# A change to a kernel

A Trainium2 kernel in raw Bass. Each change is traced through the code before it is run; then its result is given, and at the end why.

## The inputs

From the reference program:

~~~python
kernel_name = 'mk_xattn_ffn_d4_seqx_r8_99d41a'
~~~

The reference program's inputs, by name, type and shape:

~~~text
x: float32 [64, 64, 128]
ctx_1024: float32 [64, 64, 128]
mask_BxS2_bk0: bool [64, 64]
L0_xattn_Wq: float32 [128, 8]
L0_xattn_bq: float32 [8]
L0_xattn_Wout: float32 [128, 128]
L0_xattn_bout: float32 [128]
L0_ffn_Wr: float32 [128, 8]
L0_ffn_W1: float32 [8, 128, 512]
L0_ffn_W2: float32 [8, 512, 128]
L1_xattn_ifgate_w: float32 [16, 384]
L1_xattn_ifgate_b: float32 [16]
L1_xattn_outnorm_w: float32 [128]
L1_ffn_router_w: float32 [8, 128]
L1_ffn_router_b: float32 [8]
L1_ffn_lang_w: float32 [4, 128]
L1_ffn_lang_b: float32 [4]
L1_ffn_w1: float32 [8, 128, 512]
L1_ffn_b1: float32 [8, 512]
L1_ffn_w2: float32 [8, 512, 128]
L1_ffn_b2: float32 [8, 128]
L2_xattn_Wq: float32 [128, 128]
L2_xattn_bq: float32 [128]
L2_xattn_Wk: float32 [128, 128]
L2_xattn_bk: float32 [128]
L2_xattn_Wv: float32 [128, 128]
L2_xattn_bv: float32 [128]
L2_xattn_Wo: float32 [128, 128]
L2_xattn_bo: float32 [128]
L2_ffn_gate_w: float32 [16, 128]
L2_ffn_Wg: float32 [16, 512, 128]
L2_ffn_Wu: float32 [16, 512, 128]
L2_ffn_Wd: float32 [16, 128, 512]
L2_ffn_Sg: float32 [256, 128]
L2_ffn_Su: float32 [256, 128]
L2_ffn_Sd: float32 [128, 256]
L3_xattn_q_w: float32 [128, 128]
L3_xattn_q_b: float32 [128]
L3_xattn_kv_w: float32 [128, 256]
L3_xattn_kv_b: float32 [256]
L3_xattn_proj_w: float32 [128, 128]
L3_xattn_proj_b: float32 [128]
L3_ffn_rw1: float32 [128, 512]
L3_ffn_rb1: float32 [512]
L3_ffn_rw2: float32 [512, 8]
L3_ffn_rb2: float32 [8]
L3_ffn_W1: float32 [8, 128, 512]
L3_ffn_b1: float32 [8, 512]
L3_ffn_W2: float32 [8, 512, 128]
L3_ffn_b2: float32 [8, 128]
~~~

## The kernel

This version passes the check below. Parts that the changes do not touch are left out, as marked.

~~~python
from contextlib import ExitStack
import concourse.bass as bass
from concourse import mybir
STAGES = 8
ALU = mybir.AluOpType
ACT = mybir.ActivationFunctionType
F32 = mybir.dt.float32
I32 = mybir.dt.int32
U8 = mybir.dt.uint8
BF16 = mybir.dt.bfloat16
AX = mybir.AxisListType
P = 128
B, S, D = 64, 64, 128
T = B * S
NT = T // P
CH = 512
NC = T // CH
TPC = CH // P
FF = 512
# ... lines 20 to 24 left out
SEG_RING = 16
CODE0 = 63
XROW = 144
GROW = D + 2
class Kernel:
    def __init__(self, nc, ctx, dram):
# ... lines 31 to 37 left out
        self.ident = self.sb("ident", [P, P])
        self.spare = self.sb("spare", [1, 1])
        self.ones = self.sb("ones", [P, P])
        self.psum = ctx.enter_context(nc.psum_tensor("psum", [P, 8 * CH], F32))
        self.bank = [self.psum[:, i * CH:(i + 1) * CH] for i in range(8)]
    def sb(self, name, shape, dt=F32):
        return self.ctx.enter_context(self.nc.sbuf_tensor(name, shape, dt))
    def sem(self, name):
        self.sems.append(self.nc.alloc_semaphore(name=name))
        return self.sems[-1]
# ... lines 48 to 58 left out
        self.eng, self.sem, self.n = eng, sem, 0
# ... lines 60 to 67 left out
def load_inputs(k):
# ... lines 69 to 72 left out
    k.zeros = k.sb("zeros", [P, XROW])
# ... lines 74 to 78 left out
    with nc.Block() as block:
# ... lines 80 to 100 left out
        def _(pool):
            nc.gpsimd.memset(k.zeros[:], 0.0).then_inc(filled, 1)
            nc.gpsimd.memset(k.ones[:], 1.0)
            nc.gpsimd.memset(k.ident[:], 0.0).then_inc(filled, 1)
# ... lines 105 to 115 left out
class Weights:
# ... lines 117 to 120 left out
    def sb(self, name, shape, dt=F32):
        return self.st.enter_context(self.k.nc.sbuf_tensor(f"{self.tag}_{name}", shape, dt))
# ... lines 123 to 207 left out
class ContextOfMasked:
# ... lines 209 to 221 left out
    def tensor_first(self, pe):
        k, w, nc = self.k, self.w, self.k.nc
        pe.wait_ge(w.loaded, w.TOTAL)
        nc.tensor.transpose(k.bank[6][:, 0:P], w.w[:, 2, :], k.ident[:]).then_inc(self.wv_turned, 1)
# ... lines 226 to 253 left out
    def scalar_first(self, act):
# ... lines 255 to 258 left out
        nc.scalar.copy(w.wv_turned[:], k.bank[6][:, 0:P]).then_inc(self.wv_copied, 1)
        for c in range(self.EARLY):
            self.copy_key(act, c)
    def scalar_rest(self, act):
        k, w, nc = self.k, self.w, self.k.nc
        act.wait_ge(self.wvo_done, 1)
        nc.scalar.copy(w.wvo[:], k.bank[6][:, P:2 * P]).then_inc(self.wvo_copied, 1)
# ... lines 266 to 268 left out
        for c in range(NC):
            act.wait_ge(self.v_done, c + 1)
            nc.scalar.copy(flat(w.vo[:, c * TPC:(c + 1) * TPC, :]), k.bank[4 + c % 2][:]).then_inc(self.v_out, 1)
        act.wait_ge(self.row_made, 3)
        nc.scalar.copy(w.row[:], w.row_f[:]).then_inc(self.row_cast, 1)
# ... lines 274 to 282 left out
class ChoiceWeights(Weights):
    TOTAL, NX, W, SS = 64, 16, 32, 2
# ... lines 285 to 298 left out
class HeadsWeights(Weights):
    TOTAL, PARITIES, COLS = 144, 2, 9
    VW = PARITIES * COLS
    VB = 8 * VW
# ... lines 303 to 322 left out
class ContextOfHeads:
# ... lines 324 to 347 left out
    def scalar_clear(self, act, c):
        zeros = self.k.zeros[:, 0:self.w.VB].rearrange("p (o c w) -> p o c w", o=1, w=self.w.VW)
        self.k.nc.scalar.copy(self.w.vb[:, self.sequences(c)], zeros.broadcast_to((P, self.BC, 8, self.w.VW))).then_inc(self.cleared, 1)
# ... lines 351 to 372 left out
class RouterWeights(Weights):
    TOTAL, W = 64, 32
# ... lines 375 to 387 left out
def layer_norm(k, n, w):
# ... lines 389 to 394 left out
    with ExitStack() as st:
# ... lines 396 to 401 left out
        with nc.Block() as block:
            @block.vector
            def _(dve):
# ... lines 405 to 426 left out
                def copy(g):
                    dve.wait_ge(turned, g + 1)
                    nc.vector.tensor_copy(k.xnT[:, g * CH:(g + 1) * CH], k.bank[g][:]).then_inc(copied["dve"], 1)
# ... lines 430 to 460 left out
            def _(act):
# ... lines 462 to 464 left out
                def copy(g):
                    act.wait_ge(turned, g + 1)
                    nc.scalar.copy(k.xnT[:, g * CH:(g + 1) * CH], k.bank[g][:]).then_inc(copied["act"], 1)
# ... lines 468 to 476 left out
def autocorrelation_attention(k, weights):
    nc = k.nc
    DH, TOP, W = 8, 11, 32
# ... lines 480 to 482 left out
    with ExitStack() as st:
        def sb(name, shape, dt=F32):
            return st.enter_context(nc.sbuf_tensor(f"a0_{name}", shape, dt))
        def sem(name):
            return k.sem(f"a0_{name}")
# ... lines 488 to 506 left out
        with nc.Block() as block:
            @block.sync
            def _(sp):
# ... lines 510 to 512 left out
                sp.dma_start(skew[:], bass.AP(d_gram.tensor, 0, [[P + 1, S], [1, S]])).then_inc(sk, 16)
# ... lines 514 to 516 left out
                sp.dma_start(circ[:], bass.AP(d_w.tensor, 0, [[P - 1, S], [1, S]])).then_inc(ci, 16)
# ... lines 518 to 573 left out
            def _(act):
# ... lines 575 to 579 left out
                nc.scalar.copy(v[:].rearrange("m (c f) -> m c f", c=4),
                               k.psum[0:S, 0:4 * CH].rearrange("m (c f) -> m c f", c=4)[:, :, 0:P]).then_inc(vc, 1)
# ... lines 582 to 584 left out
                nc.scalar.copy(wroll[:].rearrange("m e n -> m (e n)"), k.bank[7][0:S, 0:2 * D]).then_inc(wrc, 1)
                act.wait_ge(yd, 1)
                nc.scalar.copy(y[:].rearrange("p t n -> p (t n)"), k.bank[4][:, 0:2 * D]).then_inc(yc, 1)
                k.load_root_table()
            @block.vector
            def _(dve):
# ... lines 591 to 614 left out
                for g in range(NC):
                    dve.wait_ge(om, g + 1)
                    xs = flat(k.x[:, g * TPC:(g + 1) * TPC, :])
                    nc.vector.tensor_tensor(xs, k.bank[g % 4][:], xs, ALU.add).then_inc(xa, 1)
                    dve.wait_ge(xa, g + 1)
                    for t in range(TPC):
                        tile_stats(k, g * TPC + t)
# ... lines 622 to 666 left out
def bc(ap, shape, axis):
    names = list("abcd"[:len(ap.shape)])
    if axis == len(names):
        src = " ".join(names[:-1]) + f" ({names[-1]} o)"
    else:
        src = " ".join(names[:axis]) + f" (o {names[axis]}) " + " ".join(names[axis + 1:])
    out = names[:axis] + ["o"] + names[axis:]
    return ap.rearrange(f"{src} -> {' '.join(out)}", o=1).broadcast_to(shape)
# ... lines 675 to 680 left out
def route(k, st, m, weights, beside=None):
    nc, tag = k.nc, m.tag
    def sb(name, shape, dt=F32):
        return st.enter_context(nc.sbuf_tensor(f"{tag}_{name}", shape, dt))
    SH = (P, NT, NE)
    GR = 8
    N, W = m.parts, 32
# ... lines 688 to 693 left out
    m.src = sb("src", [P, m.cols], I32) if m.choices == 2 else m.dst
    m.expert, m.code = sb("expert", [1, N], I32), sb("code", [1, N], I32)
    m.mine = sb("mine", [P, N])
    with ExitStack() as tmp:
        def tb(name, shape, dt=F32):
            return tmp.enter_context(nc.sbuf_tensor(f"{tag}_{name}", shape, dt))
# ... lines 700 to 706 left out
        begun, below = tb("begun", [P, 4, N]), tb("below", [P, N])
        tile_f, tile_no = tb("tile_f", [1, N]), tb("tile_no", [1, 2, N], I32)
        slot, sloti, sloti2 = tb("slot", [P, 2, NT]), tb("sloti", [P, 2, NT], I32), tb("sloti2", [P, 2, NT], I32)
# ... lines 710 to 727 left out
        with nc.Block() as block:
            @block.sync
            def _(sp):
                for dst, src in weights:
                    sp.dma_start(dst, src).then_inc(wl, 16)
# ... lines 733 to 735 left out
            def _(dve):
                step = Steps(dve, steps)
                TT, TS, RED = nc.vector.tensor_tensor, nc.vector.tensor_scalar, nc.vector.tensor_reduce
                def pick(src, best, onehot):
                    step(RED(best, src, AX.X, ALU.max))
                    step(TT(t1[:], src, bc(best, SH, 2), ALU.is_equal))
# ... lines 742 to 787 left out
                for c, hot in enumerate((oh1, oh2)[:m.choices]):
                    step(TT(t1[:], hot[:], slotv[:].rearrange("p e j -> p j e"), ALU.mult))
                    step(RED(slot[:, c, :], t1[:], AX.X, ALU.add))
                n = m.choices
                step(nc.vector.tensor_copy(sloti[:, 0:n], slot[:, 0:n]))
# ... lines 793 to 799 left out
                def begin_parts():
                    dve.wait_ge(rows_turned, 2)
                    late_step(nc.vector.tensor_copy(part_cols[:].rearrange("p a b -> p (a b)"), k.bank[7][:, 0:2 * P]))
                    TS(begun[:], k.part_no[:, :, 0:N], part_cols[:, 0, 0:1], None, ALU.is_ge).then_inc(parts_begun, 1)
                def finish_parts():
                    dve.wait_ge(parts_found, 1)
                    expert, upto, off_at, from_ = [k.bank[7][:, b * N:(b + 1) * N] for b in (0, 2, 3, 1)]
                    TT(m.mine[:], k.slot_at[:, 0:N], from_, ALU.is_ge).then_inc(late, 1)
                    TT(below[:], k.slot_at[:, 0:N], upto, ALU.is_lt).then_inc(late, 1)
                    TT(tile_f[:], k.iota_f[0:1, 0:N], off_at[0:1], ALU.subtract).then_inc(late, 1)
# ... lines 810 to 836 left out
                if m.choices == 2:
                    late_step(TS(choice_i[:], ti[:], 1, None, ALU.bitwise_and))
                    TS(m.src[:], m.dst[:], 1, None, ALU.arith_shift_right)
# ... lines 840 to 861 left out
            def _(pe):
# ... lines 863 to 871 left out
                for i in range(2):
                    nc.tensor.transpose(k.bank[7][:, i * P:(i + 1) * P], part_rows[:, i, :], k.ident[:]).then_inc(rows_turned, 1)
                for g in range(NG):
# ... lines 875 to 878 left out
                                                start=at == 0, stop=at == NT * m.choices - 1)
                    last.then_inc(one_used, 1)
                    if g == TURN + 1:
                        pe.wait_ge(parts_begun, 1)
                        nc.tensor.matmul(k.bank[7][:, 0:4 * N], part_cols[:, 1, :], flat(begun[:]), start=True, stop=True).then_inc(parts_found, 1)
                    if g == NG - 2 and m.b1 is not None:
                        pe.wait_ge(wl, 16 * len(weights))
                        nc.tensor.transpose(k.bank[0][:, 0:NE * HS], m.b1_rows[:], k.ident[0:NE * HS, 0:NE * HS]).then_inc(b1_turned, 1)
                if beside is not None:
                    beside.tensor_last(pe)
def count_any(m):
    return 13
def experts(k, m, out=None):
    nc, tag = k.nc, m.tag
    M, N = m.packed, m.parts
    RX, RY, RT = 28, SEG_RING, 4
    LATE = NE - 1
    BH, BY = (k.bank[4], k.bank[5]), (k.bank[6], k.bank[7])
    with ExitStack() as st:
        def sb(name, shape, dt=F32):
            return st.enter_context(nc.sbuf_tensor(f"{tag}_{name}", shape, dt))
        xs = sb("xs", [P, RX, GROW])
        slot_gate, part_gate = sb("slot_gate", [P, RY]), sb("part_gate", [P, RT])
        xsT = sb("xsT", [P, RT, P])
        w1e = sb("w1e", [P, RT, FF])
        hpre = sb("hpre", [P, 2, HS, P]) if m.b1 is not None else None
        hT = sb("hT", [P, RT, HS, P])
        y = sb("y", [P, RY, D])
# ... lines 907 to 915 stand in the diff
        second, whole, pool_added, stored = [k.sem(f"{tag}_{s}") for s in ("second_added", "first_added", "first_added_by_pool", "out_stored")]
        QUARTER = TP * m.choices * D
        results = [(m.w1, m.w2)[q // 2][:, q % 2 * QUARTER:(q % 2 + 1) * QUARTER].rearrange("p (j c d) -> p j c d", j=TP, c=m.choices)
                   for q in range(PARTS)]
        def tiles(q):
            return slice(q * TP, (q + 1) * TP)
        def code_of(eng, n):
            code = eng.value_load(m.code[0:1, n:n + 1], min_val=0, max_val=(NE - 1) * FF + RY - 1)
            return eng.snap(code & ((NE - 1) * FF)), eng.snap(code & (RY - 1))
        def last_part(t):
            return min(t + LATE, N - 1)
        def landed(eng, sems, t):
            eng.wait_ge(sems[t % len(sems)], 16 * (t // len(sems) + 1))
        def add(eng, c, q):
            eng.wait_ge(back[q], 16)
            return eng.tensor_tensor(k.x[:, tiles(q), :], results[q][:, :, c, :], k.x[:, tiles(q), :], ALU.add)
        def wait_whole(eng, q):
            eng.wait_ge((whole, pool_added)[q % 2], q // 2 + 1)
        with nc.Block() as block:
            @block.sync
            def _(sp):
                sp.wait_ge(w_copied, N)
                for u in range(RY):
                    sp.wait_ge(scattered[u], 16 * len(range(u, M, RY)))
                rows = k.d_y[0:m.choices * T, :].rearrange("(p j c) d -> p j c d", j=NT, c=m.choices)
                for q in range(PARTS):
                    sp.dma_start(results[q], rows[:, tiles(q)]).then_inc(back[q], 16)
                if out is not None:
                    for q in range(PARTS):
                        wait_whole(sp, q)
                        sp.dma_start(out[:, tiles(q), :], k.x[:, tiles(q), :]).then_inc(stored, 16)
                    sp.wait_ge(stored, 16 * PARTS)
            @block.gpsimd
            def _(pool):
                def gather(t):
                    nc.gpsimd.indirect_dma_start(xs[:, t % RX, :], None, k.d_xn,
                                                 bass.IndirectOffsetOnAxis(m.src[:, t:t + 1], 0)).then_inc(gathered[t % RX], 16)
                def scatter(t):
                    nc.gpsimd.indirect_dma_start(k.d_y, bass.IndirectOffsetOnAxis(m.dst[:, t:t + 1], 0),
                                                 y[:, t % RY, :], None).then_inc(scattered[t % RY], 16)
                for t in range(RX):
                    gather(t)
                for t in range(M):
                    if t + RX < M:
                        pool.wait_ge(x_turned, t + 1)
                        pool.wait_ge(gate_kept, t + 1)
                        gather(t + RX)
                    pool.wait_ge(y_ready, last_part(t) + 1)
                    scatter(t)
                nc.gpsimd.drain()
                for q in range(1, PARTS, 2):
                    if m.choices == 2:
                        pool.wait_ge(second, q + 1)
                    add(nc.gpsimd, 0, q).then_inc(pool_added, 1)
            @block.tensor
            def _(pe):
                def expert_of(n):
                    return pe.value_load(m.expert[0:1, n:n + 1], min_val=0, max_val=(NE - 1) * FF)
                def turn_x(g):
                    if g >= RY // TPC:
                        pe.wait_ge(x_copied, last_part(g * TPC + TPC - 1 - RY) + 1)
                    for t in range(g * TPC, (g + 1) * TPC):
                        landed(pe, gathered, t)
                        nc.tensor.transpose(k.psum[:, t % RY * P:(t % RY + 1) * P], xs[:, t % RX, 0:D], k.ident[:]).then_inc(x_turned, 1)
                def up_proj(n):
                    u = n % RT
                    pe.wait_ge(w_copied, n + 1)
                    pe.wait_ge(x_copied, n + 1)
                    wait(pe, up_read, n - 1)
                    for s in range(HS):
                        last = nc.tensor.matmul(BH[n % 2][:, s * P:(s + 1) * P], w1e[:, u, s * P:(s + 1) * P],
                                                xsT[:, u, :], start=True, stop=True)
                    last.then_inc(up, 1)
                def down_proj(n, e):
                    pe.wait_ge(activated, n + 1)
                    wait(pe, y_ready, n - 1)
                    for s in range(HS):
# ... lines 993 to 1016 stand in the diff
                    wait(act, down, n - RT + 1)
                    if m.b1 is None:
                        act.wait_ge(up, n + 1)
                        src = BH[n % 2][:]
                    else:
# ... lines 1022 to 1038 stand in the diff
            @block.vector
            def _(dve):
                codes = {}
                def bias(n):
                    dve.wait_ge(up, n + 1)
                    wait(dve, activated, n - 1)
                    nc.vector.tensor_tensor(hpre[:, n % 2], BH[n % 2][:].rearrange("p (s t) -> p s t", s=HS),
                                            bc(m.b1[:, bass.ds(codes[n][0] >> 7, HS)], (P, HS, P), 2), ALU.add).then_inc(biased, 1)
                def keep_gate(t):
                    landed(dve, gathered, t)
                    wait(dve, part_gated, last_part(t - RY) + 1 if t >= RY else 0)
                    row, at = xs[:, t % RX], slot_gate[:, t % RY:t % RY + 1]
                    if m.choices == 1:
                        nc.vector.tensor_scalar(at, row[:, D:D + 1], 1.0, None, ALU.mult).then_inc(gate_kept, 1)
                    else:
                        nc.vector.scalar_tensor_tensor(out=at, in0=row[:, D + 1:D + 2], scalar=m.second[:, t:t + 1],
                                                       in1=row[:, D:D + 1], op0=ALU.mult, op1=ALU.add).then_inc(gate_kept, 1)
                def gate_part(n):
                    dve.wait_ge(gate_kept, min(n, M - 1) + 1)
                    wait(dve, y_ready, n - RT + 1)
                    nc.vector.tensor_tensor(part_gate[:, n % RT:n % RT + 1], slot_gate[:, bass.ds(codes[n][1], 1)], m.mine[:, n:n + 1],
                                            ALU.mult).then_inc(part_gated, 1)
                def clear_y(t):
                    if t >= RY:
                        landed(dve, scattered, t - RY)
                    nc.vector.memset(y[:, t % RY, :], 0.0).then_inc(y_cleared, 1)
                def add_part(n):
                    e, slot = codes.pop(n)
                    dve.wait_ge(down, n + 1)
                    src = BY[n % 2][:, 0:D]
                    if m.b2 is not None:
                        wait(dve, y_ready, n - RT + 1)
                        nc.vector.tensor_tensor(y_sum[:, n % RT, :], src, m.b2[:, bass.ds(e >> 2, D)], ALU.add).then_inc(y_summed, 1)
                        dve.wait_ge(y_summed, n + 1)
                        src = y_sum[:, n % RT, :]
                    dve.wait_ge(part_gated, n + 1)
                    dve.wait_ge(y_cleared, min(n, M - 1) + 1)
                    wait(dve, y_ready, n)
                    rows = y[:, bass.ds(slot, 1), :].rearrange("p o d -> p (o d)")
                    nc.vector.scalar_tensor_tensor(out=rows, in0=src, scalar=part_gate[:, n % RT:n % RT + 1], in1=rows,
# ... lines 1079 to 1091 stand in the diff
                    if n + 3 < N:
                        codes[n + 3] = code_of(dve, n + 3)
                    if n + 3 < M:
                        keep_gate(n + 3)
                    if RY <= n < M:
                        clear_y(n)
                    gate_part(n)
                    add_part(n)
                def measure(q):
                    wait_whole(dve, q)
                    for t in range(TP):
                        tile_stats(k, q * TP + t)
                for q in range(PARTS):
                    if m.choices == 2:
                        add(nc.vector, 1, q).then_inc(second, 1)
                        dve.wait_ge(second, q + 1)
                    if q % 2 == 0:
                        add(nc.vector, 0, q).then_inc(whole, 1)
                    elif out is None and q == 1:
                        measure(0)
                if out is None:
                    for q in range(1, PARTS):
                        measure(q)
def token_logits(k, tag, lg, w, cols, loaded, total, bias=None):
    nc = k.nc
    W = 32
    with ExitStack() as st:
        lgT = st.enter_context(nc.sbuf_tensor(f"{tag}_lgT", [P, 2, CH], F32))
        done, copied_a, copied_d, turned = [k.sem(f"{tag}_logits_{s}") for s in ("done", "copied_act", "copied_dve", "turned")]
        with nc.Block() as block:
            @block.tensor
            def _(pe):
# ... lines 1124 to 1129 left out
                for r in range(2):
                    pe.wait_ge((copied_a, copied_d)[r], 1)
                    for b in range(4):
                        last = nc.tensor.transpose(k.bank[2 + r][:, b * P:(b + 1) * P], lgT[:, r, b * P:(b + 1) * P], k.ident[:])
                    last.then_inc(turned, 1)
            @block.scalar
            def _(act):
                act.wait_ge(done, 1)
                nc.scalar.copy(lgT[:, 0, :], k.bank[0][:]).then_inc(copied_a, 1)
# ... lines 1139 to 1151 left out
def moe_top1(k, weights):
    nc = k.nc
    with ExitStack() as st:
        def sb(name, shape, dt=F32):
            return st.enter_context(nc.sbuf_tensor(name, shape, dt))
# ... lines 1157 to 1194 left out
def mlstm(k, weights):
    nc = k.nc
    NH, DH, CAP = 8, 16, 15.0
    G, W = NH // 2, 32
    HW = DH + 1
    VW = 2 * HW
    VB = G * VW
    ROW = T // 4
    HALF = ROW // 2
    with ExitStack() as st:
        def sb(name, shape, dt=F32):
            return st.enter_context(nc.sbuf_tensor(f"a1_{name}", shape, dt))
        def sem(name):
            return k.sem(f"a1_{name}")
# ... lines 1209 to 1253 left out
        S_BANKS = k.psum[:, 0:4 * CH].rearrange("p (g f) -> p g f", g=4)[:, :, 0:6 * S].rearrange("p g (b x) -> p g b x", b=2)[:, :, :, 0:S]
        E_BANKS = k.psum[:, 4 * CH:6 * CH].rearrange("p (b f) -> p b f", b=2)[:, :, 0:G * S]
        def pv_bank(u):
            return k.bank[6 + u]
        def load_maxima(eng, p):
            for u in range(2):
                for b in range(2):
                    at = 4 * u + 2 * b + p
                    src = d_m.rearrange("(g p) (m u b t) -> p u b m g t", p=2, u=2, b=2, t=S)[p, u, b]
                    eng.dma_start(mrow[at:at + 1].rearrange("o m (g t) -> o m g t", g=G), src).then_inc(m_in, 16)
        def spread_values(n, copy):
            h, q = n % 2, n // 2
            bs = slice(q * B // 2, (q + 1) * B // 2)
            copy(vb[h * S:(h + 1) * S, bs, :, h * HW:h * HW + DH],
                 v2[h * S:(h + 1) * S].rearrange("s (b g t d) -> s b g t d", b=B, t=2, d=DH)[:, bs, :, h, :]).then_inc(spread, 1)
        with nc.Block() as block:
# ... lines 1270 to 1284 left out
            def _(pool):
# ... lines 1286 to 1302 left out
                def norm(m, u):
                    pool.wait_ge(evacuated, m + 1)
                    wait(pool, reduced, m - 1)
                    hm = v2[:, bass.ds(m * VB, VB)].rearrange("p (h w) -> p h w", w=HW)[:, :, 0:DH]
                    g.tensor_tensor(sq[u][:], hm, hm, ALU.mult).then_inc(squared, 1)
                    g.tensor_tensor(hg.rearrange("p j h d -> p (j h d)")[:, bass.ds(m * D, D)].rearrange("p (h d) -> p h d", d=DH), hm,
                                    gain[:].rearrange("p (h d) -> p h d", d=DH), ALU.mult).then_inc(gained, 1)
                def body(m, u):
                    wait(pool, s_done, m - 1)
                    g.tensor_tensor(qs[u][:], k.xnT[:, bass.ds(m * P, P)], k.ones[:], ALU.mult)
                    g.tensor_tensor(km[u][:], bc(k.ctxT[:, bass.ds(m * P, P)].rearrange("d (b s) -> d b s", b=2), (P, 2, 2, S), 2),
# ... lines 1314 to 1319 left out
                for c in range(NT // 8):
                    js = slice(8 * c, 8 * c + 8)
                    pool.wait_ge(scaled, c + 1)
                    xs = flat(k.x[:, js, :])
                    g.tensor_tensor(xs, hg[:, js].rearrange("p j h d -> p (j h d)"), xs, ALU.add).then_inc(x_added, 1)
            @block.tensor
            def _(pe):
                pe.wait_ge(w_ready, 1)
                for q in (1, 0):
                    for i, src in enumerate((k.xnT, k.ctxT)):
                        for r in range(2):
                            for c in range(4):
                                at = c * ROW + r * HALF
                                last = nc.tensor.matmul(k.bank[2 * q + r][c * W:(c + 1) * W, :], w[:, q, i, :], src[:, at:at + HALF],
# ... lines 1334 to 1337 left out
                for n in range(16):
                    block_n = pre_i.rearrange("q r f -> q (r f)")[:, n * S:(n + 1) * S]
                    for h in range(2):
                        last = nc.tensor.matmul(k.bank[4 + n // 4][h * S:(h + 1) * S, (n % 4) * P:(n % 4 + 1) * P], block_n, k.ident[:],
                                                start=True, stop=True)
                last.then_inc(a_turned, 1)
                def decay(m, u):
                    if reached(m, 1):
                        pe.wait_ge(e_ready, m)
                    for b in range(2):
                        last = nc.tensor.matmul(k.bank[4 + b][:, 0:G * S], neg[:, 2 * (2 * u + b):2 * (2 * u + b) + 2, :].rearrange("r p s -> r (p s)"),
                                                mrow[:].rearrange("o m f -> o (m f)")[:, bass.ds((m - u) * (G * S // 2), G * S)],
# ... lines 1350 to 1360 left out
                def weigh(m, u):
# ... lines 1362 to 1364 left out
                    both = vbuf[:, bass.ds(2 * m * VB, 3 * VB)]
# ... lines 1366 to 1385 left out
                for n in range(8):
                    last = nc.tensor.transpose(k.bank[6 + n // 4][:, (n % 4) * P:(n % 4 + 1) * P],
                                               pre_f.rearrange("q r f -> q (r f)")[:, n * P:(n + 1) * P], k.ident[:])
# ... lines 1389 to 1393 left out
            def _(act):
# ... lines 1395 to 1409 left out
                nc.scalar.copy(neg[S:, :, :], bc(k.ident[S:, S:], (S, 8, S), 1)).then_inc(negated, 1)
# ... lines 1411 to 1440 left out
            def _(dve):
# ... lines 1442 to 1484 left out
                def square_sum(m, u):
                    dve.wait_ge(squared, m + 1)
                    nc.vector.tensor_reduce(ss[:].rearrange("p j h -> p (j h)")[:, bass.ds(m * NH, NH)], sq[u][:], AX.X, ALU.add).then_inc(reduced, 1)
# ... lines 1488 to 1496 left out
                nc.vector.tensor_copy(em[:].rearrange("p (c n) h -> p n c h", c=4),
                                      k.psum[:, 6 * CH:8 * CH].rearrange("p (n c w) -> p n c w", c=4, w=W)[:, :, :, 0:NH]).then_inc(em_copied, 1)
# ... lines 1499 to 1524 left out
def moe_langs(k, weights):
    nc = k.nc
    NL = 4
    with ExitStack() as st:
        def sb(name, shape, dt=F32):
            return st.enter_context(nc.sbuf_tensor(f"f1_{name}", shape, dt))
# ... lines 1531 to 1534 left out
        both = sb("both", [P, NT, NE + NL])
# ... lines 1536 to 1569 left out
def moe_mlp_router(k, weights):
    nc = k.nc
    with ExitStack() as st:
        def sb(name, shape, dt=F32):
            return st.enter_context(nc.sbuf_tensor(f"f3_{name}", shape, dt))
# ... lines 1575 to 1577 left out
        W, GC = 32, 4
# ... lines 1579 to 1583 left out
        up, act_done, down, copied, turned = [k.sem("f3_router_" + s) for s in (
            "up_done", "relu_done", "second_done", "logits_copied", "logits_turned")]
        with nc.Block() as block:
            @block.tensor
            def _(pe):
                pe.wait_ge(got, weights.TOTAL)
                def ups(c):
                    for s in range(HS):
                        wait(pe, act_done, HS * (c - 1) + s + 1)
                        nc.tensor.matmul(k.bank[s][:], rw1[:, s * P:(s + 1) * P], k.xnT[:, c * CH:(c + 1) * CH],
                                         start=True, stop=True).then_inc(up, 1)
                def downs(r):
# ... lines 1596 to 1600 left out
                    last.then_inc(down, 1)
# ... lines 1602 to 1616 left out
            def _(act):
                act.wait_ge(got, weights.TOTAL)
                for c in range(NC):
                    if c >= len(hidden):
                        act.wait_ge(down, 1)
                    for s in range(HS):
                        act.wait_ge(up, HS * c + s + 1)
                        nc.scalar.activation(hidden[c % len(hidden)][:, s, :], k.bank[s][:], ACT.Relu, bias=rb1[:, s:s + 1]).then_inc(act_done, 1)
            @block.vector
            def _(dve):
                dve.wait_ge(got, weights.TOTAL)
                for r in range(2):
                    dve.wait_ge(down, r + 1)
# ... lines 1630 to 1636 left out
def masked_attention(k, w):
# ... lines 1638 to 1641 left out
    with ExitStack() as st:
        def sb(name, shape, dt=F32):
            return st.enter_context(nc.sbuf_tensor(f"a2_{name}", shape, dt))
        def sem(name):
            return k.sem(f"a2_{name}")
# ... lines 1647 to 1651 left out
        dropped, zeroed, biased, q_done, q_out, s_done, maxed, shifted, expd, summed, inverted, turned, pT_ready, pv, added = [sem(n) for n in (
            "masks_made", "weights_zeroed", "x_biased", "q_done", "q_copied", "scores_done", "maximum_found", "scores_shifted", "exp_done",
            "sums_done", "sums_inverted", "weights_turned", "turned_copied", "pv_done", "x_added")]
        with nc.Block() as block:
            @block.gpsimd
            def _(pool):
                for u in range(2):
                    nc.gpsimd.memset(pd[u][:], 0.0).then_inc(zeroed, 1)
                for g in range(G):
                    gs = slice(g * GP, (g + 1) * GP)
                    nc.gpsimd.tensor_tensor(k.x[:, gs, :], k.x[:, gs, :], bc(w.bias[:], (P, GP, D), 1), ALU.add).then_inc(biased, 1)
# ... lines 1663 to 1710 left out
            def _(act):
# ... lines 1712 to 1728 left out
                for g in range(G):
                    if g + 2 < G:
                        copy_queries(g + 2)
                    for h in range(H):
# ... lines 1733 to 1735 left out
                        nc.scalar.copy(flat(pT[:, h * TPC:(h + 1) * TPC, :]), k.bank[4 + h][:]).then_inc(pT_ready, 1)
# ... lines 1737 to 1740 left out
            def _(dve):
# ... lines 1742 to 1758 left out
                def add(g):
                    dve.wait_ge(biased, g + 1)
# ... lines 1761 to 1778 left out
def multi_head_attention(k, weights):
    nc = k.nc
    NH, DH = 16, 8
    NB, NS = 4, 4
    NC8 = NH // 2
    VW = 2 * (DH + 1)
    VN = S
    VB = NC8 * VW
    SCALE = DH ** -0.5
    with ExitStack() as st:
        def sb(name, shape, dt=F32):
            return st.enter_context(nc.sbuf_tensor(f"a3_{name}", shape, dt))
        def sem(name):
            return k.sem(f"a3_{name}")
# ... lines 1793 to 1797 left out
        slot = sb("slot", [P, NS])
# ... lines 1799 to 1824 left out
        with nc.Block() as block:
            @block.gpsimd
            def _(pool):
# ... lines 1828 to 1836 left out
                def body(m, u):
                    if isinstance(m, int):
                        pool.wait_ge(q_out, m // TPC + 1)
# ... lines 1840 to 1842 left out
                    g.tensor_tensor(km[u][:], bc(kT[:, ts].rearrange("d (b s) -> d b s", b=2), (P, 2, NS, S), 2),
                                    slot[:].rearrange("d (o h w) -> d o h w", o=1, w=1).broadcast_to((P, 2, NS, S)), ALU.mult).then_inc(kq_ready, 1)
                    xs = flat(k.x[:])[:, bass.ds(m * D, D)]
                    g.tensor_tensor(xs, xs, pb[:], ALU.add).then_inc(x_biased, 1)
# ... lines 1847 to 1853 left out
            def _(pe):
# ... lines 1855 to 1886 left out
                def turn_heads(m, u):
                    pe.wait_ge(o_ready, m + 1)
                    wait(pe, added, m)
                    nc.tensor.transpose(OT[:, 0:P], o[u][:].rearrange("r c h d -> r (c h d)"), k.ident[:]).then_inc(o_turned, 1)
# ... lines 1891 to 1917 left out
            def _(act):
# ... lines 1919 to 1925 left out
                def copy_turned(m, u):
                    for q in range(2):
# ... lines 1928 to 1930 left out
                        nc.scalar.copy(flat(pT[u][:, 4 * q:4 * q + 4, :]), k.bank[4 + q][:]).then_inc(pT_ready, 1)
                def copy_heads(m, u):
                    act.wait_ge(o_turned, m + 1)
                    wait(act, out_done, m - 1)
                    nc.scalar.copy(oT[u][:], OT[:, 0:P]).then_inc(oT_ready, 1)
# ... lines 1936 to 1947 left out
            def _(dve):
# ... lines 1949 to 1951 left out
                nc.vector.tensor_reduce(slot[:], k.head16[:].rearrange("d (g h) -> d h g", g=NB), AX.X, ALU.add).then_inc(bias_made, 1)
# ... lines 1953 to 1974 left out
                def add(m):
                    dve.wait_ge(out_done, m + 1)
                    dve.wait_ge(x_biased, m + 1)
                    xs = flat(k.x[:])[:, bass.ds(m * D, D)]
                    TT(xs, OT[:, 2 * P:3 * P], xs, ALU.add).then_inc(added, 1)
# ... lines 1980 to 1998 left out
def expert_choice(k, weights):
    nc = k.nc
    NX, CAP = 16, 2 * T // 16
    CT = CAP // P
    SC = (P, NT, NX)
    DIGITS = 15
    W, SS, LO, HI = 32, 2, 32, 16
    EG = P // LO
# ... lines 2007 to 2010 left out
    with ExitStack() as st:
        def sb(name, shape, dt=F32):
            return st.enter_context(nc.sbuf_tensor(f"f2_{name}", shape, dt))
        def sem(name):
            return k.sem(f"f2_{name}")
# ... lines 2016 to 2041 left out
        slots = sb("slots", [P, HI, EG])
        bits = sb("bits", [P, EG, CT], I32)
        token = sb("token", [P, NX, CT], I32)
        xs = sb("xs", [P, 2, CT, XROW])
        kept = sb("kept", [P, 2, CT])
        xsT = sb("xsT", [P, 2, CAP])
# ... lines 2048 to 2058 left out
        gathered = [[sem(f"gathered{u}{t}") for t in range(CT)] for u in range(2)]
        scattered, loaded = sem("scattered"), [sem(f"w_loaded{u}") for u in range(2)]
        turned, xsT_ready, up, gelu, mul, down, y_ready, scores_kept = [sem(s) for s in (
# ... lines 2062 to 2067 left out
        with nc.Block() as block:
            @block.sync
            def _(sp):
# ... lines 2071 to 2074 left out
                def weights(i):
                    for u in range(2):
                        e = 2 * i + u
                        wait(sp, down, e - 1)
                        for dst, name in ((wg[:, u], "WgT"), (wu[:, u], "WuT")):
                            src = k.dram[name].rearrange("e d f -> (e d) f")[bass.ds(e * D, D)]
                            sp.dma_start(dst, src).then_inc(loaded[u], 16)
                        src = k.dram["WdT"].rearrange("e f d -> (e f) d")[bass.ds(e * FF, FF)]
                        sp.dma_start(wd[:, u], src.rearrange("(s h) d -> h s d", s=HS)).then_inc(loaded[u], 16)
# ... lines 2084 to 2095 left out
            def _(pool):
# ... lines 2097 to 2139 left out
                def gather(e):
                    if e % EG == 0:
                        pool.wait_ge(tokens_ready, e // EG + 1)
                    for t in range(CT):
                        nc.gpsimd.indirect_dma_start(xs[:, e % 2, t, :], None, k.d_xs,
                                                     bass.IndirectOffsetOnAxis(token[:, e, t:t + 1], 0)).then_inc(gathered[e % 2][t], 16)
# ... lines 2146 to 2149 left out
                for e in range(NX):
# ... lines 2151 to 2154 left out
                    pool.wait_ge(y_ready, e + 1)
# ... lines 2156 to 2161 left out
            def _(pe):
# ... lines 2163 to 2207 left out
                nc.tensor.transpose(k.bank[5][:, 0:P], thr_w[:], k.ident[:]).then_inc(thr_turned, 1)
# ... lines 2209 to 2237 left out
                def turn(i, u):
                    e = 2 * i + u
                    wait(pe, xsT_ready, e)
                    for t in range(CT):
                        pe.wait_ge(gathered[u][t], 16 * (i + 1))
                        last = nc.tensor.transpose(k.bank[0][:, t * P:(t + 1) * P], xs[:, u, t, 0:D], k.ident[:])
                    last.then_inc(turned, 1)
                def up_slice(i, u, s):
# ... lines 2246 to 2252 left out
                    last.then_inc(up, 1)
                def body(i, group=0, end=False):
                    for u in range(2):
# ... lines 2256 to 2270 left out
                        wait(pe, y_ready, e)
# ... lines 2272 to 2275 left out
                        last.then_inc(down, 1)
# ... lines 2277 to 2293 left out
            def _(act):
                act.wait_ge(lgT_done, 1)
                nc.scalar.copy(lgT[:, 0, :], k.bank[6][:]).then_inc(lgT_copied0, 1)
# ... lines 2297 to 2300 left out
                def read_up(c, s):
# ... lines 2302 to 2304 left out
                    nc.scalar.copy(us[:, c % 2, s, :], k.bank[2 + s][:]).then_inc(sh_read, 1)
                def read_out(c):
                    act.wait_ge(sh_down, c + 1)
                    wait(act, sh_added, c - 1)
                    nc.scalar.copy(so[:, c % 2, :], k.bank[4][:]).then_inc(sh_out, 1)
# ... lines 2310 to 2315 left out
                def copy(i, u):
                    e = 2 * i + u
                    act.wait_ge(turned, e + 1)
                    wait(act, up, HS * (e - 1))
                    nc.scalar.copy(xsT[:, u, :], k.bank[0][:]).then_inc(xsT_ready, 1)
# ... lines 2321 to 2511 left out
def kernel(**inputs):
# ... lines 2513 to 2517 left out
    for name, a in lay_out(inputs).items():
# ... lines 2519 to 2522 left out
        dram[name] = nc.dram_tensor(f"in_{name}", a.shape, mybir.dt.from_np(a.dtype), kind="ExternalInput").ap()
    dram["out"] = nc.dram_tensor("out", (B, S, D), F32, kind="ExternalOutput").ap()
# ... lines 2525 to 2527 left out
~~~

## The check

Each version is built for the chip and then run in the instruction-level simulator with its race detector on. The run must end, and the outputs must be finite and agree with the reference within bounds. A version can fail by a data race, a semaphore race, a deadlock, NaN or inf, wrong values, a read of memory that it has not written, or a refusal by the build. The simulator fills memory that was never written with NaN and refuses most reads of bytes that still belong to an earlier tile.

## Change 1, to the kernel above

~~~diff
--- before.py
+++ after.py
@@ -907,9 +907,9 @@
         y_sum = sb("y_sum", [P, RT, D]) if m.b2 is not None else None
         gathered = [k.sem(f"{tag}_gathered{u}") for u in range(RX)]
         scattered = [k.sem(f"{tag}_scattered{u}") for u in range(RY)]
-        x_turned, x_copied, w_copied, up, biased, activated, down, y_ready, gate_kept, y_summed, y_cleared, part_gated = [k.sem(f"{tag}_{s}") for s in (
+        x_turned, x_copied, w_copied, up, biased, activated, down, y_ready, gate_kept, y_summed, y_cleared, part_gated, first_turned = [k.sem(f"{tag}_{s}") for s in (
             "x_turned", "x_copied", "w_copied", "up_done", "biased", "activated", "down_done", "y_ready", "gate_kept", "y_summed",
-            "y_cleared", "part_gated")]
+            "y_cleared", "part_gated", "first_turned")]
         up_read = activated if m.b1 is None else biased
         PARTS, TP = 4, NT // 4
         back = [k.sem(f"{tag}_y_back{q}") for q in range(PARTS)]
@@ -993,24 +993,37 @@
                         last = nc.tensor.matmul(BY[n % 2][:, 0:D], hT[:, n % RT, s, :], m.w2[:, bass.ds(e + s * D, D)],
                                                 start=s == 0, stop=s == HS - 1)
                     last.then_inc(down, 1)
+                def turn_first(n):
+                    for t in range(n + 1):
+                        landed(pe, gathered, t)
+                        nc.tensor.transpose(BY[n][:, t * P:(t + 1) * P], xs[:, t, 0:D], k.ident[:]).then_inc(first_turned, 1)
+                turn_first(0)
+                up_proj(0)
+                turn_first(1)
                 turn_x(0)
-                up_proj(0)
                 up_proj(1)
                 for n in range(N):
                     e = expert_of(n)
                     if n + 2 < N:
                         up_proj(n + 2)
-                    if n % TPC == 0 and n + TPC < M:
+                    if n % TPC == 1 and n - 1 + TPC < M:
                         turn_x(n // TPC + 1)
                     down_proj(n, e)
             @block.scalar
             def _(act):
-                codes = {}
+                codes, slots = {}, {}
+                def read_code(n):
+                    codes[n], slots[n] = code_of(act, n)
                 def copy_x(n):
-                    codes[n], slot = code_of(act, n)
+                    slot = slots.pop(n)
                     act.wait_ge(x_turned, min(n // TPC * TPC + TPC, M))
                     wait(act, up, n - RT + 1)
                     nc.scalar.copy(xsT[:, n % RT, :], k.psum[:, bass.ds(slot * P, P)]).then_inc(x_copied, 1)
+                def copy_first(n):
+                    slot = slots.pop(n)
+                    act.wait_ge(first_turned, (1, 3)[n])
+                    src = BY[0][:, 0:P] if n == 0 else BY[1][:, bass.ds(act.snap(slot & 1) * P, P)]
+                    nc.scalar.copy(xsT[:, n, :], src).then_inc(x_copied, 1)
                 def copy_w(n):
                     nc.scalar.copy(w1e[:, n % RT, :], m.w1[:, bass.ds(codes.pop(n), FF)]).then_inc(w_copied, 1)
                 def activate(n):
@@ -1022,17 +1035,26 @@
                         act.wait_ge(biased, n + 1)
                         src = hpre[:, n % 2].rearrange("p s t -> p (s t)")
                     nc.scalar.activation(hT[:, n % RT].rearrange("p s t -> p (s t)"), src, m.act).then_inc(activated, 1)
-                for n in range(4):
-                    copy_x(n)
+                nc.scalar.activation(k.spare[:], k.zeros[0:1, 0:1], m.act)
+                for n in range(2):
+                    read_code(n)
                     copy_w(n)
-                    if 1 <= n < 3:
-                        activate(n - 1)
+                copy_first(0)
+                copy_first(1)
+                read_code(2)
+                copy_w(2)
+                activate(0)
+                copy_x(2)
+                read_code(3)
+                copy_w(3)
+                activate(1)
                 for n in range(N):
-                    if n + 4 < N:
-                        copy_x(n + 4)
+                    if n + 3 < N:
+                        copy_x(n + 3)
                     if n + 2 < N:
                         activate(n + 2)
                     if n + 4 < N:
+                        read_code(n + 4)
                         copy_w(n + 4)
                 if out is None:
                     k.load_root_table()
@@ -1079,13 +1101,13 @@
                                                    op0=ALU.mult, op1=ALU.add).then_inc(y_ready, 1)
                 for t in range(RY):
                     clear_y(t)
-                for t in range(3):
-                    keep_gate(t)
                 for n in range(3):
                     codes[n] = code_of(dve, n)
                 for n in range(2):
+                    keep_gate(n)
                     if m.b1 is not None:
                         bias(n)
+                keep_gate(2)
                 for n in range(N):
                     if n + 2 < N and m.b1 is not None:
                         bias(n + 2)
~~~

### Trace

1. Hunks in diff order.
 - Semaphore list: one more, `first_turned`, name appended in both tuples (13 and 13).
 - PE: `turn_first(n)` transposes tiles 0..n into `BY[n]` (banks 6, 7); `turn_x(0)` moves behind `up_proj(0)`; the later `turn_x` moves from `n % TPC == 0` to `== 1`.
 - ACT: `read_code` is split from `copy_x`; `copy_first` reads `BY`; a dummy activation writes `k.spare`; `copy_x` runs three ahead while `copy_w` stays four ahead.
 - DVE: `keep_gate(0..2)` is interleaved with `bias(0..1)`.

2. Which tile does each early part use? `last_part(t) = min(t + LATE, N - 1)` and the tile number is the part number minus an expert offset (`tile_f = iota_f - off_at`). Part 0 therefore has tile 0, and part 1 has tile 1 or tile 0. `copy_first(0)` reads `BY[0][:, 0:P]`, tile 0. `copy_first(1)` reads `BY[1]` at `(slot & 1) * P`, columns 0..127 or 128..255. `turn_first(1)` writes exactly tiles 0 and 1 there. The code lines that build `m.code` are left out, but `slot` is used against `t % RY` in passing lines. No unwritten column is read.

3. Counts on `first_turned`: `turn_first(0)` gives 1, `turn_first(1)` gives 2 and 3. `act.wait_ge(first_turned, (1, 3)[n])` waits for 1 and 3. PE alone increments it, so each threshold has one meaning. Both transposes into bank 7 are complete before ACT reads it, and bank 6 gets no second write until `down_proj(0)`.

4. Can `down_proj` overwrite `BY` while ACT still reads it? `down_proj(0)` writes bank 6 after `up_proj(0)`, which waited `x_copied >= 1`, the increment of `copy_first(0)`. `down_proj(1)` writes bank 7 after `up_proj(1)`, which waited `x_copied >= 2`. Closed for both banks. DVE reads banks 6 and 7 only after `down`.

5. Start-up by hand.
 - PE: transpose tile 0 once gathered; `up_proj(0)` needs `w_copied 1` and `x_copied 1`.
 - ACT: `copy_w(0)`, `copy_w(1)`, `copy_first(0)`. Nothing there needs `up_proj`.
 - PE then does `turn_first(1)`, `turn_x(0)` (gathers only, all 28 issued unconditionally) and `up_proj(1)` with `x_copied 2`.
 - ACT: `copy_w(2)`; `activate(0)` needs `up 1`, or `biased 1`; `copy_x(2)` needs `x_turned 4`; `copy_w(3)`; `activate(1)` needs `up 2`, or `biased 2`.
 - DVE: `keep_gate(0)`, `bias(0)` on `up 1`, `keep_gate(1)`, `bias(1)` on `up 2`. No PE or ACT step before these waits needs `gate_kept`. Pool needs `gate_kept 1` only for gather 28.
 No cycle.

6. Steady state. PE n=0: `up_proj(2)` needs `x_copied 3`, `w_copied 3`, `up_read 1`; all given before. PE n=1: `up_proj(3)` needs `x_copied 4` from `copy_x(3)` in ACT trip 0, which needs only `x_turned 4`. Then `turn_x(1)` raises `x_turned` to 8. PE n=2: `up_proj(4)` needs `copy_x(4)` (ACT trip 1, `x_turned 8`, present) and `copy_w(4)` (ACT trip 0, after `activate(2)`, which needs `up 3`, present). In general group g is turned at PE n = 4g-3, and its first reader, part 4g, is needed at PE n = 4g-2. Placement is just in time but sufficient.

7. `turn_x(g)` for g>=4 waits `x_copied >= last_part(4g - 13) + 1`, at most 4g-12+LATE. At n = 4g-3, `up_proj(4g-1)` has already required `x_copied >= 4g`. That suffices for LATE up to 12. The definition of NE is left out; even beyond that bound the wait was formed the same way, and the later position makes it easier than n = 4g-4. The last group: `n - 1 + TPC < M` is `4g < M`, so the same groups are turned as before, each once.

8. Has `copy_w` lost its protection? Earlier `copy_x(n + 4)` waited `up >= n + 1` ahead of `copy_w(n + 4)`, whose slot n % 4 is read by `up_proj(n)`. Now `copy_x(n + 3)` waits only `up >= n`. But `activate(n + 2)` stands between; it waits `up >= n + 3`, or `biased >= n + 3`, and `bias` waited `up` for the same count. Whenever n+4 < N, n+2 < N also holds. The slot is free. `copy_w(0..3)` use fresh slots. `xsT` slot (n+3) % 4 was read by `up_proj(n - 1)`, and `up >= n` covers it.

9. Dictionary flow: `slots[3]` is read before trip 0; trip n pops n+3 and reads n+4. Last read is N-1 in trip N-5, popped in trip N-4. `codes.pop(n)` always follows its `read_code`. No missing key.

10. `xs` reuse: pool's gather 28 waits `x_turned 1`, a transpose issued after all of `turn_first`. The Trainium skill, on TensorE, states that MATMULs complete in program order, so the extra reads of tiles 0 and 1 are finished. For the same reason `gathered[0]` and `gathered[1]` cannot pass 16 while PE's repeated `landed` waits are pending.

11. New activation: `k.spare` is [1,1], input `k.zeros[0:1, 0:1]`, filled in `load_inputs`. Operands are fp32 SBUF, legal for ScalarE, with a finite input. Its body sharing `k.spare` with `load_root_table` is on the same engine, and ACT has since waited for `down`, which PE raised after `activated`; ScalarE's queue is strict FIFO by the Trainium skill. The body of that helper is left out.

12. PSUM banks: ACT reading groups in banks 0-3 against PE's `turn_x(g)` on bank g % 4. Old readers are covered by the `x_copied` wait, new ones by `x_turned >= n//4*4+4`. Banks 6 and 7 were closed in step 4. SP's wait for `w_copied` N still counts N copies, so `m.w1` is not overwritten early.

13. Weighing: no fault found. The riskiest new accesses are the transposes in `BY`, closed by `x_copied` in `up_proj(0)` and `up_proj(1)`, and `copy_w(n + 4)` without its old wait, closed by `activate(n + 2)`. The forecast is a pass, with a small remainder for left-out helpers and register handling.

Verdict before the run: it passes the check (chance of passing: 90 in 100).

### Result

The version passed the check. It also gave the right result on a Trainium2 chip.

## Why change 1 passed

A near version failed with a data race:

~~~text
PsumBankConflict: PSUM bank conflict (core 0): PE WRITE(psum) and the earlier Activation READ(psum) both use PSUM bank 0, partitions 0-31, and nothing orders them: the earlier instruction is Activation instruction #41 and engine PE is only synchronized with Activation instructions through #37.
Prior Instruction I-3202 : ACT TensorCopy out=[dt.float32@f0_xsT_set:[[512, 128], [1, 128]]] in=[dt.float32@psum_set:R[Activation_tmp_3209][[4096, 128], [1, 128]]]  update:S[f0_x_copied]++1
[cut]
~~~

From that version to this one (the hunks that bear on the fault; one other is left out):

~~~diff
--- before.py
+++ after.py
@@ -972,9 +972,10 @@
                 def expert_of(n):
                     return pe.value_load(m.expert[0:1, n:n + 1], min_val=0, max_val=(NE - 1) * FF)
-                def turn_x(t):
-                    if t >= RY:
-                        pe.wait_ge(x_copied, last_part(t - RY) + 1)
-                    landed(pe, gathered, t)
-                    nc.tensor.transpose(k.psum[:, t % RY * P:(t % RY + 1) * P], xs[:, t % RX, 0:D], k.ident[:]).then_inc(x_turned, 1)
+                def turn_x(g):
+                    if g >= RY // TPC:
+                        pe.wait_ge(x_copied, last_part(g * TPC + TPC - 1 - RY) + 1)
+                    for t in range(g * TPC, (g + 1) * TPC):
+                        landed(pe, gathered, t)
+                        nc.tensor.transpose(k.psum[:, t % RY * P:(t % RY + 1) * P], xs[:, t % RX, 0:D], k.ident[:]).then_inc(x_turned, 1)
                 def up_proj(n):
                     u = n % RT
@@ -993,8 +994,12 @@
                                                 start=s == 0, stop=s == HS - 1)
                     last.then_inc(down, 1)
+                def turn_first(n):
+                    for t in range(n + 1):
+                        landed(pe, gathered, t)
+                        nc.tensor.transpose(BY[n][:, t * P:(t + 1) * P], xs[:, t, 0:D], k.ident[:]).then_inc(first_turned, 1)
+                turn_first(0)
+                up_proj(0)
+                turn_first(1)
                 turn_x(0)
-                turn_x(1)
-                up_proj(0)
-                turn_x(2)
                 up_proj(1)
                 for n in range(N):
@@ -1002,7 +1007,7 @@
                     if n + 2 < N:
                         up_proj(n + 2)
+                    if n % TPC == 1 and n - 1 + TPC < M:
+                        turn_x(n // TPC + 1)
                     down_proj(n, e)
-                    if n + 3 < M:
-                        turn_x(n + 3)
             @block.scalar
             def _(act):
@@ -1012,7 +1017,12 @@
                 def copy_x(n):
                     slot = slots.pop(n)
-                    act.wait_ge(x_turned, min(n, M - 1) + 1)
+                    act.wait_ge(x_turned, min(n // TPC * TPC + TPC, M))
                     wait(act, up, n - RT + 1)
                     nc.scalar.copy(xsT[:, n % RT, :], k.psum[:, bass.ds(slot * P, P)]).then_inc(x_copied, 1)
+                def copy_first(n):
+                    slot = slots.pop(n)
+                    act.wait_ge(first_turned, (1, 3)[n])
+                    src = BY[0][:, 0:P] if n == 0 else BY[1][:, bass.ds(act.snap(slot & 1) * P, P)]
+                    nc.scalar.copy(xsT[:, n, :], src).then_inc(x_copied, 1)
                 def copy_w(n):
                     nc.scalar.copy(w1e[:, n % RT, :], m.w1[:, bass.ds(codes.pop(n), FF)]).then_inc(w_copied, 1)
@@ -1030,6 +1040,6 @@
                     read_code(n)
                     copy_w(n)
-                copy_x(0)
-                copy_x(1)
+                copy_first(0)
+                copy_first(1)
                 read_code(2)
                 copy_w(2)
~~~

The easiest break is a PSUM bank shared by four tiles. `TPC` is 4 and a bank is `CH` = 512 columns, so tiles 0 to 3 all lie in bank 0.

The near version turned one tile per `turn_x(t)`, and `copy_x` waited only for `min(n, M - 1) + 1`. PE could therefore write one tile of bank 0 while ScalarE read another. Its message names this kind of pair: a PE write and Activation #41 reading `psum` into `f0_xsT_set`, both in bank 0, with PE synchronized only through #37. Two such pairs stand unordered at the start: `turn_x(1)` against `copy_x(0)`, because PE waits for no copy before it, and `turn_x(2)` against `copy_x(1)`, because `up_proj(0)` waits only for the first copy. The message does not name the tiles.

Here `copy_x` waits for `min(n // TPC * TPC + TPC, M)`, so the group of tile n and every earlier group are complete before the read. `turn_x(g)` for g >= 4 first waits for `x_copied` at the last reader of that bank's old group.

Parts 0 and 1 start before group 0 is complete, but they read banks 6 and 7. The first read waits for `first_turned` 1 and the second for 3, and `down_proj` refills those banks only after `x_copied` 1 and 2.

The deciding rule is stated by the message and by the Trainium skill on PSUM: order engines by bank and quadrant, even at disjoint columns.

The trace in hindsight. The forecast was right. Steps 3, 4 and 12 decided it: bank 7 is read only at `first_turned` 3, `down_proj` follows the copies, and `copy_x` waits for the whole group.



Recounted: group g is turned at n = 4g-3, and part 4g is needed at n = 4g-2. `copy_x(n + 3)` waits for `up` n, and `activate(n + 2)` needs n+3.

Step 2 rested on the unseen making of `m.code`, step 7 on the unseen `NE`, and step 11 on the body of `load_root_table`. The pass settles these for the tested inputs. No step checked that M is a multiple of 4, which `turn_x` needs; the run bears it out.

To carry over. When transposes and the copies that read them are reordered for an earlier start, check each PSUM bank rather than each tile: every write into the bank and every read by the other engine in the same quadrant must be ordered, one before the other.
